# A change to a kernel

A Trainium2 kernel in raw Bass. Each change is traced through the code before it is run; then its result is given, and at the end why.

## The inputs

From the reference program:

~~~python
kernel_name = 'mk_conv_preact_d2_conv_nchw32_r2_99e93e'
_drawn_inputs = setup_inputs
def setup_inputs(seed: int=0):
    np.random.seed(seed)
    _w = jnp.asarray
    def _rec_inputs():
        import jax
        import jax.numpy as jnp
        _gk = jax.random.key(seed)
        x = -0.000125 + 0.9999 * jax.random.normal(jax.random.fold_in(_gk, 1), (16, 32, 128, 128), jnp.float32)
        return x
    x = _rec_inputs()
    def _L0_conv_setup():
        import jax, jax.numpy as jnp
        import numpy as np
        STRIDE = 1
        PADDING = 1
        key = jax.random.key(seed)
        k1, k2 = jax.random.split(key)
        x = jax.random.normal(k1, (16, 32, 128, 128), dtype=jnp.float32)
        weight = jax.random.normal(k2, (32, 32, 3, 3), dtype=jnp.float32) * 0.05
        threshold = jnp.array([0.04], dtype=jnp.float32)
        return {'x': x, 'weight': weight, 'threshold': threshold}
    _L0_conv_all = _L0_conv_setup()
    _L0_conv_in = {k: v for k, v in _L0_conv_all.items() if k in ('weight', 'threshold')}
    del _L0_conv_all
    def _L1_conv_setup():
        import jax, jax.numpy as jnp
        import numpy as np
        BS, CIN, COUT, H, W, K = (16, 32, 32, 112, 112, 5)
        key = jax.random.key(seed)
        k1, k2 = jax.random.split(key)
        img = jax.random.normal(k1, (BS, CIN, H, W), dtype=jnp.float32)
        kernel = jax.random.uniform(k2, (COUT, CIN, K, K), dtype=jnp.float32, minval=-0.1, maxval=0.1)
        bias = jnp.zeros((COUT,), dtype=jnp.float32)
        return {'img': img, 'kernel': kernel, 'bias': bias}
    _L1_conv_all = _L1_conv_setup()
    _L1_conv_in = {k: v for k, v in _L1_conv_all.items() if k in ('kernel', 'bias')}
    del _L1_conv_all
    return {'x': x, 'L0_conv_weight': _L0_conv_in['weight'], 'L0_conv_threshold': _L0_conv_in['threshold'], 'L1_conv_kernel': _L1_conv_in['kernel'], 'L1_conv_bias': _L1_conv_in['bias']}
def setup_inputs(seed=0):
    import zlib
    import numpy as np
    out = dict(_drawn_inputs(seed))
    spreads = {'L1_conv_bias': (0.0, 0.1)}
    factors = {}
    for name, (base, spread) in spreads.items():
        noise = np.random.default_rng([zlib.crc32(name.encode()), seed]).standard_normal(out[name].shape)
        drawn = base * np.exp(spread * noise) if base else spread * noise
        out[name] = jnp.asarray(drawn.astype(out[name].dtype))
    for name, factor in factors.items():
        out[name] = (out[name] * factor).astype(out[name].dtype)
    return out
~~~

## The kernel

This version passes the check below. Parts that the changes do not touch are left out, as marked.

~~~python
from contextlib import ExitStack
import concourse.bass as bass
import concourse.mybir as mybir
F32 = mybir.dt.float32
F16 = mybir.dt.float16
U32 = mybir.dt.uint32
ALU = mybir.AluOpType
ACT = mybir.ActivationFunctionType
AX = mybir.AxisListType
C = 32
Q = 4
P = Q * C
K3, K5 = 3, 5
GROUP = 2
EPS = 1e-5
BANKS = 4
LAG = 3
ALONE = 8
MEMBERS = Q * GROUP
T3, T5 = K3 * K3, K5 * K5
X3_BANK, X5_BANK = 0, 4
X_SLOTS, MID_SLOTS = 2, 5
XB_SLOTS, MB_SLOTS = 6, 3
PIECES = 2
PIX = 2.0 ** 7
WTOP = 2.0 ** 14
def two_blocks(nc, x, w3_dram, thr_dram, w5_dram, bias_dram, mix_dram, out):
    N, _, H, W = x.shape
    HALVES = 2 * N
    STEPS = HALVES + LAG
    PITCH = W + 4
    A = H // (2 * Q * Q)
    R3, R5 = A * Q + K3 - 1, A * Q + K5 - 1
    with ExitStack() as ctx:
        def sbuf(name, shape, dt=F32):
            return ctx.enter_context(nc.sbuf_tensor(name, shape, dt))
        def sem(name):
            return ctx.enter_context(nc.semaphore(name))
        mv_dram = nc.dram_tensor("mv_scratch", (N, P, 2, 2), F32, kind="Internal").ap()
        x_bands = sbuf("x_bands", [P, XB_SLOTS, R3, W])
        mid_bands = sbuf("mid_bands", [P, MB_SLOTS, R5, W])
        x_own = sbuf("x_own", [P, X_SLOTS, BANKS, A * W])
        mid = sbuf("mid", [P, MID_SLOTS, BANKS, A * W])
        conv_out = sbuf("conv_out", [P, BANKS, A * W])
        x3_hi = sbuf("x3_hi", [P, R3, PITCH], F16)
        x3_lo = sbuf("x3_lo", [P, R3, PITCH], F16)
        x5_hi = sbuf("x5_hi", [P, R5, PITCH], F16)
        x5_lo = sbuf("x5_lo", [P, R5, PITCH], F16)
        mix_in = sbuf("mix_in", [P, P + MEMBERS])
        mix, which = mix_in[:, 0:P], mix_in[:, P:P + MEMBERS]
# ... lines 51 to 58 left out
        sums = sbuf("sums", [P, 2, 2])
        gmean = sbuf("gmean", [P, 2])
        gvar = sbuf("gvar", [P, 2])
        root = sbuf("root", [P, 2])
        rinv = sbuf("rinv", [P, 2])
        newton = sbuf("newton", [P, 2])
        gscale = sbuf("gscale", [P, 2])
        nbias = sbuf("nbias", [P, 2])
        zeros = sbuf("zeros", [P, 2 * W])
        w3 = sbuf("w3", [P, T3, C])
        w5 = sbuf("w5", [P, T5, C])
        w3n = sbuf("w3n", [P, T3, C])
        s3_hi = sbuf("s3_hi", [P, T3, C], F16)
        s3_lo = sbuf("s3_lo", [P, T3, C], F16)
        s5_hi = sbuf("s5_hi", [P, T5, C], F16)
        s5_lo = sbuf("s5_lo", [P, T5, C], F16)
# ... lines 75 to 79 left out
        total = sbuf("total", [P, 2])
# ... lines 81 to 85 left out
        bound = sbuf("bound", [P, 2])
        power = sbuf("power", [P, 2])
        wfac = sbuf("wfac", [P, 2])
        unscale = sbuf("unscale", [P, 2])
        psum = ctx.enter_context(nc.psum_tensor("psum", [P, 8, A * W], F32))
        w3_loaded = sem("w3_loaded")
        thr_loaded = sem("thr_loaded")
        w_loaded = sem("w_loaded")
        w5_bounded = sem("w5_bounded")
        bias_loaded = sem("bias_loaded")
        w5_scaled = sem("w5_scaled")
        w5_hi_made = sem("w5_hi_made")
# ... lines 98 to 101 left out
        w5_split = sem("w5_split")
        x_bands_in = [sem(f"x_bands_in{n}") for n in range(XB_SLOTS)]
        mid_bands_in = [sem(f"mid_bands_in{n}") for n in range(MB_SLOTS)]
        x_own_in = [sem(f"x_own_in{n}") for n in range(X_SLOTS)]
# ... lines 106 to 124 left out
        hi3_done = sem("hi3_done")
# ... lines 126 to 133 left out
        scaled = sem("scaled")
# ... lines 135 to 146 left out
        def has3(s):
            return 0 <= s < HALVES
        def has5(s):
            return LAG <= s < HALVES + LAG
        def exchanged(s):
            if s == 2:
                return [("x", 2)]
            if not (LAG <= s < HALVES and s % 2):
                return []
            return [("mid", s // 2)] + ([("x", (s + 3) // 2)] if (s + 3) // 2 < N else [])
        EXCHANGES = [s for s in range(HALVES) if exchanged(s)]
        def exchange_number(s):
            return EXCHANGES.index(s) + 1
        LATE = HALVES - LAG - 1
        HALF_BANKS = BANKS // 2
        LAST = HALVES - 1
        LAST_GROUPS = (slice(HALF_BANKS, BANKS), slice(0, HALF_BANKS))
        def added_before(k, b):
            return BANKS * min(k, LATE) + HALF_BANKS * max(k - LATE, 0) + b
        def column(kind):
            return slice(0, 1) if kind == "x" else slice(1, 2)
        ROOTS = [("x", 0), ("x", 1), ("mid", 0)] + [stat for t in range(HALVES) for stat in exchanged(t)]
        MOVES = Q * Q + 2
        ON_SCALAR = range(1, LAG + 1)
        CLEARED = 4 + XB_SLOTS + 2 * MB_SLOTS
        def quad(q):
            return slice(q * C, (q + 1) * C)
        def own_rows(image, r, j):
            return image.rearrange("c (r i m j) w -> r j c (i m) w", r=2, i=BANKS, j=Q)[r, j]
        def as_rows(t, j, slot, banks=slice(0, BANKS)):
            return t[quad(j), slot, banks, :].rearrange("p i (m w) -> p (i m) w", w=W)
        def band(r, i, halo):
            first = A * Q * (BANKS * r + i) - halo
            return max(first, 0), min(first + A * Q + 2 * halo, H), max(-first, 0)
        def pad_rows(r, halo):
            return (0, slice(0, halo)) if r == 0 else (Q - 1, slice(A * Q + halo, A * Q + 2 * halo))
        def piece(h, i, j):
            first = A * i - (1 if j >= 2 and i else 0)
            last = A * (i + 1) + (1 if j < 2 and i + 1 < BANKS else 0)
            top = 2 + j + A * (first - A * i)
            return (mid_bands[quad(i), h % MB_SLOTS, top:top + A * (last - first - 1) + 1:A, :],
                    as_rows(mid, j, h % MID_SLOTS)[:, first:last, :])
        block = ctx.enter_context(nc.Block())
        @block.sync
        def _(sp):
            def load_own(h):
                for j in range(Q):
                    sp.dma_start(as_rows(x_own, j, h % X_SLOTS), own_rows(x[h // 2], h % 2, j),
                                 ).then_inc(x_own_in[h % X_SLOTS], 16)
            def store_out(k, banks, quads=range(Q)):
                for j in quads:
                    sp.dma_start(own_rows(out[k // 2], k % 2, j)[:, A * banks.start:A * banks.stop, :],
                                 as_rows(mid, j, k % MID_SLOTS, banks)).then_inc(out_stored[k % MID_SLOTS], 16)
            def load_bands(h):
                for i in range(Q):
                    y0, y1, at = band(h % 2, i, 1)
                    sp.dma_start(x_bands[quad(i), h % XB_SLOTS, at:at + y1 - y0, :], x[h // 2][:, y0:y1, :],
                                 ).then_inc(x_bands_in[h % XB_SLOTS], 16)
            def move_mid(h):
                sp.wait_ge(mid_made, PIECES * (h + 1))
                for i in range(Q):
                    for j in range(Q):
                        to, rows = piece(h, i, j)
                        sp.dma_start(to, rows).then_inc(mid_bands_in[h % MB_SLOTS], 16)
            def move_edges(n, source, to):
                sp.wait_ge(mid_made, PIECES * (2 * n + source + 1))
                for e in range(2):
                    if source < to:
                        sp.dma_start(mid_bands[quad(0), (2 * n + 1) % MB_SLOTS, e, :],
                                     mid[quad(2 + e), 2 * n % MID_SLOTS, BANKS - 1, (A - 1) * W:A * W],
                                     ).then_inc(mid_bands_in[(2 * n + 1) % MB_SLOTS], 16)
                    else:
                        sp.dma_start(mid_bands[quad(Q - 1), 2 * n % MB_SLOTS, 2 + A * Q + e, :],
                                     mid[quad(e), (2 * n + 1) % MID_SLOTS, 0, 0:W],
                                     ).then_inc(mid_bands_in[2 * n % MB_SLOTS], 16)
            for q in range(Q // 2):
                sp.dma_start(w3[quad(q), :, :], w3_dram.rearrange("i a b o -> i (a b) o")).then_inc(w3_loaded, 16)
            load_bands(0)
            load_bands(1)
            load_bands(2)
            for q in range(Q):
                sp.dma_start(w5[quad(q), :, :], w5_dram.rearrange("i a b o -> i (a b) o")).then_inc(w_loaded, 16)
            load_bands(3)
            load_own(0)
            load_own(1)
            sp.wait_ge(mid_made, PIECES)
            load_own(2)
            move_mid(0)
            move_edges(0, 1, 0)
            load_bands(4)
            load_own(3)
            move_edges(0, 0, 1)
            load_bands(5)
            move_mid(2)
            load_bands(6)
            load_bands(7)
            sp.wait_ge(a5_whole, 1)
            load_own(LAG + 1)
            move_edges(1, 1, 0)
            move_edges(1, 0, 1)
            move_mid(LAG)
            load_own(LAG + 2)
            load_bands(8)
            for s in range(LAG + 1, STEPS + 1):
                if has5(s - 1):
                    k = s - 1 - LAG
                    if k < LATE:
                        sp.wait_ge(out_added, BANKS * (k + 1))
                        store_out(k, slice(0, BANKS))
                    elif k == LAST:
                        for g, banks in enumerate(LAST_GROUPS):
                            sp.wait_ge(last_out, g + 1)
                            store_out(k, banks, range(Q // 2))
                    else:
                        sp.wait_ge(late_added, k - LATE + 1)
                        store_out(k, slice(HALF_BANKS, BANKS))
                        sp.wait_ge(out_added, added_before(k, HALF_BANKS))
                        store_out(k, slice(0, HALF_BANKS))
                if has3(s + XB_SLOTS - 1):
                    sp.wait_ge(norm1, s + 1)
                    load_bands(s + XB_SLOTS - 1)
                if has3(s):
                    if s % 2:
                        move_edges(s // 2, 1, 0)
                        move_edges(s // 2, 0, 1)
                    move_mid(s)
                    if has3(s + X_SLOTS):
                        load_own(s + X_SLOTS)
            for n in range(MID_SLOTS):
                sp.wait_ge(out_stored[n], 16 * Q * sum(1 if k < LATE else 2 for k in range(n, HALVES, MID_SLOTS)))
        @block.gpsimd
        def _(pool):
            for t in (x3_hi, x3_lo, x5_hi, x5_lo):
                nc.gpsimd.memset(t[:, :, 0:2], 0.0)
                nc.gpsimd.memset(t[:, :, PITCH - 2:PITCH], 0.0).then_inc(zeroed, 1)
            cleared = 4
            for n in range(XB_SLOTS):
                pool.wait_ge(zeroed, cleared)
                q, at = pad_rows(n % 2, 1)
                nc.gpsimd.memset(x_bands[quad(q), n, at, :], 0.0).then_inc(zeroed, 1)
                cleared += 1
            for n in range(MB_SLOTS):
                for r in range(2):
                    pool.wait_ge(zeroed, cleared)
                    q, at = pad_rows(r, 2)
                    nc.gpsimd.memset(mid_bands[quad(q), n, at, :], 0.0).then_inc(zeroed, 1)
                    cleared += 1
            pool.wait_ge(zeroed, CLEARED)
            pool.wait_ge(mid_made, PIECES * 2)
            for i in range(Q):
                for j in range(Q):
                    to, rows = piece(1, i, j)
                    pool.dma_start(to, rows).then_inc(mid1_moved, 16)
                if i == 1:
                    pool.wait_ge(w5_bounded, 1)
                    nc.gpsimd.tensor_scalar(w5[:, :, :], w5[:, :, :], wfac[:, 1:2], None, ALU.mult).then_inc(w5_scaled, 1)
                elif i == 2:
                    pool.wait_ge(w5_hi_made, 1)
                    nc.gpsimd.tensor_tensor(s5_lo[:, :, :], w5[:, :, :], s5_hi[:, :, :], ALU.subtract).then_inc(w5_split, 1)
            def add_out(k, b):
                pool.wait_ge(conv5_out, added_before(k, b + 1))
                m = mid[:, k % MID_SLOTS, b, :]
                nc.gpsimd.tensor_tensor(m, m, conv_out[:, b, :], ALU.add).then_inc(out_added, 1)
            for k in range(LAST):
                for b in range(BANKS if k < LATE else HALF_BANKS):
                    add_out(k, b)
                if k == LATE + 1:
                    pool.wait_ge(bias_loaded, 16 * Q)
                    pool.wait_ge(norm2, HALVES)
                    m = mid[:, LAST % MID_SLOTS, :, :]
                    nc.gpsimd.tensor_scalar(m, m, bias[:, 0:1], None, ALU.add).then_inc(bias_added, 1)
        @block.scalar
        def _(act):
            def take_root(stat):
                act.wait_ge(var_ready, ROOTS.index(stat) + 1)
                at = column(stat[0])
                nc.scalar.activation(root[:, at], gvar[:, at], ACT.Sqrt).then_inc(root_ready, 1)
            def high3(h):
                act.wait_ge(norm1, h + 1)
                if h:
                    act.wait_ge(high3_whole, h)
                nc.scalar.activation(x3_hi[:, :, 2:2 + W], x_bands[:, h % XB_SLOTS, :, :], ACT.Copy).then_inc(hi3_done, 1)
                act.drain().then_inc(x3_hi_go, 1)
            def high3_first():
                act.wait_ge(scale_known, 1)
                act.wait_ge(zeroed, CLEARED)
                nc.scalar.activation(x3_hi[:, :, 2:2 + W], x_bands[:, 0, :, :], ACT.Identity,
                                     bias=nbias[:, 0:1], scale=gscale[:, 0:1]).then_inc(act_scaled, 1)
                act.wait_ge(act_scaled, 1)
                q, at = pad_rows(0, 1)
                nc.scalar.activation(x3_hi[quad(q), at, 2:2 + W], zeros[quad(q), 0:W].rearrange("p (a w) -> p a w", w=W),
                                     ACT.Copy).then_inc(hi3_done, 1)
                act.drain().then_inc(x3_hi_go, 1)
            def high5_first():
                nonlocal by_scalar
                by_scalar += 1
                act.wait_ge(scale_known, 3)
                act.wait_ge(mid_bands_in[0], 16 * MOVES)
                nc.scalar.activation(x5_hi[:, :, 2:2 + W], mid_bands[:, 0, :, :], ACT.Identity,
                                     bias=nbias[:, 1:2], scale=gscale[:, 1:2]).then_inc(act_scaled, 1)
                act.wait_ge(act_scaled, by_scalar)
                q, at = pad_rows(0, 2)
                nc.scalar.activation(x5_hi[quad(q), at, 2:2 + W], zeros[quad(q), :].rearrange("p (a w) -> p a w", w=W),
                                     ACT.Copy).then_inc(hi5_done, 1)
            def high_w5():
                act.wait_ge(w5_scaled, 1)
                nc.scalar.activation(s5_hi[:, :, :], w5[:, :, :], ACT.Copy).then_inc(w5_hi_made, 1)
            def high5(k):
                act.wait_ge(norm2, k + 1)
                if k:
                    act.wait_ge(a5_whole, k)
                nc.scalar.activation(x5_hi[:, :, 2:2 + W], mid_bands[:, k % MB_SLOTS, :, :], ACT.Copy).then_inc(hi5_done, 1)
            def scale_by(which, v):
                nonlocal by_scalar
                by_scalar += 1
                at = slice(which, which + 1)
                nc.scalar.activation(v, v, ACT.Identity, bias=nbias[:, at], scale=gscale[:, at]).then_inc(act_scaled, 1)
                act.wait_ge(act_scaled, by_scalar)
            def normalize3(h):
                act.wait_ge(scale_known, 1 if h < 2 else 2)
                act.wait_ge(x_bands_in[h % XB_SLOTS], 16 * Q * (h // XB_SLOTS + 1))
                act.wait_ge(bn_x, BANKS * (h + 1))
                scale_by(0, x_bands[:, h % XB_SLOTS, :, :])
                q, at = pad_rows(h % 2, 1)
                nc.scalar.activation(x_bands[quad(q), h % XB_SLOTS, at, :],
                                     zeros[quad(q), 0:W].rearrange("p (a w) -> p a w", w=W), ACT.Copy).then_inc(norm1, 1)
            def normalize5(k):
                n = k % MB_SLOTS
                act.wait_ge(scale_known, 3 + k // 2)
                act.wait_ge(mid_bands_in[n], 16 * (MOVES * (k // MB_SLOTS + 1) - (Q * Q if n == 1 else 0)))
                if k == 1:
                    act.wait_ge(mid1_moved, 16 * Q * Q)
                scale_by(1, mid_bands[:, n, :, :])
                q, at = pad_rows(k % 2, 2)
                nc.scalar.activation(mid_bands[quad(q), n, at, :],
                                     zeros[quad(q), :].rearrange("p (a w) -> p a w", w=W), ACT.Copy).then_inc(norm2, 1)
            def take_conv5(k, b):
                if k == 0 and b == 0:
                    act.wait_ge(bias_loaded, 16 * Q)
                act.wait_ge(b5_whole, k + 1)
                if k:
                    act.wait_ge(out_added, added_before(k - 1, b + 1))
                nc.scalar.activation(conv_out[:, b, :], psum[:, X5_BANK + b, :], ACT.Identity,
                                     bias=bias[:, 0:1], scale=unscale[:, 1:2]).then_inc(conv5_out, 1)
            def spread_stats(s):
                e = exchange_number(s)
                act.wait_ge(mv_ready, e)
                act.dma_start(mv_dram[e - 1], mv[:, :, :]).then_inc(mv_out, 16)
            def gather_stats(s):
                e = exchange_number(s)
                act.wait_ge(mv_out, 16 * e)
                act.dma_start(every_mv[:, :, :, :].rearrange("p q k v -> p (q k v)"),
                              mv_dram[e - 1:e].rearrange("a q k v -> a (q k v)").to_broadcast([P, 4 * P]),
                              ).then_inc(mv_in, 16)
            act.dma_start(thr[:, :], thr_dram.rearrange("(a o) -> a o", a=1).to_broadcast([P, 1])).then_inc(thr_loaded, 16)
            for q in range(Q // 2, Q):
                act.dma_start(w3[quad(q), :, :], w3_dram.rearrange("i a b o -> i (a b) o")).then_inc(w3_loaded, 16)
            act.dma_start(mix_in[:, :], mix_dram).then_inc(mix_loaded, 16)
            for q in range(Q):
                act.dma_start(bias[quad(q), :], bias_dram.rearrange("(o a) -> o a", a=1)).then_inc(bias_loaded, 16)
            by_scalar = 1
            act.wait_ge(zeros_set, 1)
# ... lines 409 to 412 left out
            for s in range(STEPS + 1):
                gathered = exchanged(s - 1)
                if has5(s - 1) and s <= LAST + LAG:
                    k = s - 1 - LAG
                    for b in range(BANKS if k < LATE else HALF_BANKS):
                        take_conv5(k, b)
                if LATE + LAG < s <= LAST + LAG:
                    act.wait_ge(late_out, s - LATE - LAG)
                if s == LAG:
                    act.wait_ge(w5_split, 1)
                if has5(s):
                    act.drain().then_inc(x5_hi_go, 1)
                if s == LAG:
                    spread_stats(s - 1)
                if gathered:
                    gather_stats(s - 1)
                    for stat in gathered:
                        take_root(stat)
                if s == 0:
                    high3(1)
                    take_root(("x", 1))
                    normalize3(2)
                elif s == 1:
                    high3(2)
                    normalize3(3)
                elif s == 2:
                    high3(3)
                    high_w5()
                    take_root(("mid", 0))
                    high5_first()
                else:
                    if has5(s + 1):
                        normalize5(s + 1 - LAG)
                    if has3(s + 1):
                        high3(s + 1)
                    if has5(s + 1):
                        high5(s + 1 - LAG)
                if exchanged(s) and s >= LAG:
                    spread_stats(s)
            for g, banks in enumerate(LAST_GROUPS):
                act.wait_ge(last_out, g + 1)
                for j in range(Q // 2, Q):
                    act.dma_start(own_rows(out[LAST // 2], LAST % 2, j)[:, A * banks.start:A * banks.stop, :],
                                  as_rows(mid, j, LAST % MID_SLOTS, banks)).then_inc(out_stored[LAST % MID_SLOTS], 16)
        @block.vector
        def _(dve):
# ... lines 459 to 464 left out
            def own_step(ins):
                steps_w[0] += 1
                ins.then_inc(wchain, 1)
                dve.wait_ge(wchain, steps_w[0])
            def stat_step(ins):
                steps_g[0] += 1
                ins.then_inc(gstep, 1)
                dve.wait_ge(gstep, steps_g[0])
            def over_partitions(to, src):
                n = src.shape[1]
                own_step(nc.vector.tensor_copy(across[:, 0:n, :], src.unsqueeze(2).to_broadcast([P, n, C])))
                own_step(nc.vector.transpose(turned[:, 0:n, :].rearrange("p n c -> p (n c)"),
                                             across[:, 0:n, :].rearrange("p n c -> p (n c)")))
                own_step(nc.vector.tensor_reduce(to, turned[:, 0:n, :], AX.X, ALU.add))
            def largest(w, n):
                own_step(nc.vector.tensor_reduce(bound[:, n:n + 1], w[:, :, :].rearrange("p t o -> p (t o)"), AX.X,
                                                 ALU.max, apply_absolute_value=True))
            def power_of_two(n):
                at = slice(n, n + 1)
                own_step(nc.vector.tensor_scalar(power[:, at], total[:, at], 2.0 ** -100, None, ALU.max))
                own_step(nc.vector.tensor_scalar(power[:, at].bitcast(U32), power[:, at].bitcast(U32), 0x7F800000, None,
                                                 ALU.bitwise_and))
                own_step(nc.vector.reciprocal(wfac[:, at], power[:, at]))
                own_step(nc.vector.tensor_scalar(wfac[:, at], wfac[:, at], WTOP, None, ALU.mult))
            def undo_power(n):
                at = slice(n, n + 1)
                nc.vector.tensor_scalar(unscale[:, at], power[:, at], 1.0 / (WTOP * PIX), None, ALU.mult)
            def split_w3():
                own_step(nc.vector.tensor_scalar(w3n[:, :, :], w3n[:, :, :], wfac[:, 0:1], None, ALU.mult))
                own_step(nc.vector.tensor_copy(s3_hi[:, :, :], w3n[:, :, :]))
                nc.vector.tensor_tensor(s3_lo[:, :, :], w3n[:, :, :], s3_hi[:, :, :], ALU.subtract).then_inc(w3_go, 1)
            def setup3():
                dve.wait_ge(w3_loaded, 16 * Q)
# ... lines 498 to 513 left out
                undo_power(0)
            def stats_in(h, banks):
                dve.wait_ge(x_bands_in[h % XB_SLOTS], 16 * Q * (h // XB_SLOTS + 1))
                for b in banks:
                    rows = x_bands[:, h % XB_SLOTS, 1 + A * b:1 + A * (b + 1), :]
                    nc.vector.bn_stats(bn_in[:, h // 2 % 2, h % 2, b, :], rows.rearrange("p a w -> p (a w)")).then_inc(bn_x, 1)
            def aggregate(kind, n, told=None):
                if kind == "x":
                    dve.wait_ge(bn_x, BANKS * 2 * (n + 1))
                    src = bn_in[:, n % 2, :, :, :]
                else:
                    dve.wait_ge(bn_mid, BANKS * 2 * (n + 1))
                    src = bn_out[:, :, :, :]
                ins = nc.vector.bn_aggr(mv[:, 0 if kind == "x" else 1, :], src.rearrange("p r b k -> p (r b k)"))
                if told is not None:
                    ins.then_inc(told, 1)
            def set_apart(kind, n):
                at = 0 if kind == "x" else 1
                dve.wait_ge(bn_x if kind == "x" else bn_mid, BANKS * 2 * (n + 1))
                src = bn_in[:, n % 2, :, :, :] if kind == "x" else bn_out[:, :, :, :]
                stat_step(nc.vector.bn_aggr(mv[:, at, :], src.rearrange("p r b k -> p (r b k)")))
                dve.wait_ge(mix_loaded, 16)
                for v in range(2):
                    nc.vector.tensor_scalar(apart[:, v, :], which, mv[:, at, v:v + 1], None, ALU.mult).then_inc(apart_go, 1)
            def combine(stat):
                at = column(stat[0])
                dve.wait_ge(members_mixed, ROOTS.index(stat) + 1)
                stat_step(nc.vector.tensor_copy(members[:, :, :].rearrange("p v r -> p (v r)"), psum[:, X5_BANK, 0:2 * MEMBERS]))
                nc.vector.scalar_tensor_tensor(product[:, 0, 0:MEMBERS], members[:, 1, :], 1.0, ones[:, 0:MEMBERS],
                                               ALU.mult, ALU.mult, accum_out=sums[:, 0, at])
                stat_step(nc.vector.scalar_tensor_tensor(product[:, 1, 0:MEMBERS], members[:, 0, :], 1.0, ones[:, 0:MEMBERS],
                                                         ALU.mult, ALU.mult, accum_out=gmean[:, at]))
                stat_step(nc.vector.tensor_scalar(deviation[:, 0:MEMBERS], members[:, 0, :], float(MEMBERS), gmean[:, at],
                                                  ALU.mult, ALU.subtract))
                stat_step(nc.vector.scalar_tensor_tensor(product[:, 0, 0:MEMBERS], deviation[:, 0:MEMBERS], 1.0 / MEMBERS,
                                                         deviation[:, 0:MEMBERS], ALU.mult, ALU.mult,
                                                         accum_out=sums[:, 1, at]))
                nc.vector.scalar_tensor_tensor(gvar[:, at], sums[:, 0, at], EPS, sums[:, 1, at],
                                               ALU.add, ALU.add).then_inc(var_ready, 1)
            def group_stats(stat):
                at = column(stat[0])
                means, variances = every_mv[:, :, at.start, 0], every_mv[:, :, at.start, 1]
                nc.vector.scalar_tensor_tensor(product[:, 0, :], variances, 1.0, mix, ALU.mult, ALU.mult,
                                               accum_out=sums[:, 0, at])
                stat_step(nc.vector.scalar_tensor_tensor(product[:, 1, :], means, 1.0, mix, ALU.mult, ALU.mult,
                                                         accum_out=gmean[:, at]))
                stat_step(nc.vector.scalar_tensor_tensor(deviation[:, :], means, gmean[:, at], mix,
                                                         ALU.subtract, ALU.mult))
                stat_step(nc.vector.scalar_tensor_tensor(product[:, 0, :], deviation[:, :], float(Q * GROUP), deviation[:, :],
                                                         ALU.mult, ALU.mult, accum_out=sums[:, 1, at]))
                nc.vector.scalar_tensor_tensor(gvar[:, at], sums[:, 0, at], EPS, sums[:, 1, at],
                                               ALU.add, ALU.add).then_inc(var_ready, 1)
            def scale_of(stat):
                at = column(stat[0])
                dve.wait_ge(root_ready, ROOTS.index(stat) + 1)
                stat_step(nc.vector.reciprocal(rinv[:, at], root[:, at]))
                stat_step(nc.vector.tensor_tensor(newton[:, at], gvar[:, at], rinv[:, at], ALU.mult))
                stat_step(nc.vector.tensor_tensor(newton[:, at], newton[:, at], rinv[:, at], ALU.mult))
                stat_step(nc.vector.tensor_scalar(newton[:, at], newton[:, at], -0.5, 1.5, ALU.mult, ALU.add))
                stat_step(nc.vector.scalar_tensor_tensor(gscale[:, at], rinv[:, at], PIX, newton[:, at],
                                                         ALU.mult, ALU.mult))
                if stat[0] == "mid" or stat[1] < 2:
                    nc.vector.scalar_tensor_tensor(nbias[:, at], gmean[:, at], -1.0, gscale[:, at],
                                                   ALU.mult, ALU.mult).then_inc(scale_known, 1)
            def normalize3(h):
                dve.wait_ge(x_bands_in[h % XB_SLOTS], 16 * Q * (h // XB_SLOTS + 1))
                if h == 0:
                    dve.wait_ge(hi3_done, 1)
                v = x_bands[:, h % XB_SLOTS, :, :]
                nc.vector.tensor_scalar(v, v, gmean[:, 0:1], gscale[:, 0:1], ALU.subtract, ALU.mult).then_inc(scaled, 1)
                dve.wait_ge(scaled, h + 1 - (len(ON_SCALAR) if h else 0))
                q, at = pad_rows(h % 2, 1)
                pad = x_bands[quad(q), h % XB_SLOTS, at, :]
                if h:
                    nc.vector.memset(pad, 0.0).then_inc(norm1, 1)
                else:
                    nc.vector.memset(pad, 0.0).then_inc(first_cleared, 1)
                    dve.wait_ge(first_cleared, 1)
                    nc.vector.drain().then_inc(norm1, 1)
            def normalize5_first():
                dve.wait_ge(mid_bands_in[0], 16 * MOVES)
                dve.wait_ge(hi5_done, 1)
                v = mid_bands[:, 0, :, :]
                nc.vector.tensor_scalar(v, v, gmean[:, 1:2], gscale[:, 1:2], ALU.subtract, ALU.mult).then_inc(mid_scaled, 1)
                dve.wait_ge(mid_scaled, 1)
                q, at = pad_rows(0, 2)
                nc.vector.memset(mid_bands[quad(q), 0, at, :], 0.0).then_inc(first_cleared, 1)
                dve.wait_ge(first_cleared, 2)
                nc.vector.drain().then_inc(norm2, 1)
            def low3(h):
                dve.wait_ge(hi3_done, h + 1)
                if h:
                    dve.wait_ge(c3_whole, h)
                nc.vector.tensor_tensor(x3_lo[:, :, 2:2 + W], x_bands[:, h % XB_SLOTS, :, :], x3_hi[:, :, 2:2 + W],
                                        ALU.subtract).then_inc(x3_lo_go, 1)
            def low5(k):
                dve.wait_ge(hi5_done, k + 1)
                if k:
                    dve.wait_ge(b5_whole, k)
                nc.vector.tensor_tensor(x5_lo[:, :, 2:2 + W], mid_bands[:, k % MB_SLOTS, :, :], x5_hi[:, :, 2:2 + W],
                                        ALU.subtract).then_inc(x5_lo_go, 1)
            def take_conv3(h):
                if h >= MID_SLOTS:
                    dve.wait_ge(out_stored[h % MID_SLOTS], 16 * Q * (h // MID_SLOTS))
                dve.wait_ge(x_own_in[h % X_SLOTS], 16 * Q * (h // X_SLOTS + 1))
                dve.wait_ge(c3_whole, h + 1)
                each = BANKS // PIECES
                for p in range(PIECES):
                    at = slice(each * p, each * (p + 1))
                    nc.vector.scalar_tensor_tensor(mid[:, h % MID_SLOTS, at, :],
                                                   psum[:, X3_BANK + at.start:X3_BANK + at.stop, :], unscale[:, 0:1],
                                                   x_own[:, h % X_SLOTS, at, :], ALU.mult, ALU.add).then_inc(mid_made, 1)
                dve.drain().then_inc(bank3_go, 1)
            def stats_out(h):
                for b in range(BANKS):
                    dve.wait_ge(mid_made, PIECES * h + b * PIECES // BANKS + 1)
                    nc.vector.bn_stats(bn_out[:, h % 2, b, :], mid[:, h % MID_SLOTS, b, :]).then_inc(bn_mid, 1)
            def take_late(k):
                dve.wait_ge(b5_whole, k + 1)
                if k == LATE:
                    dve.wait_ge(bias_loaded, 16 * Q)
                    dve.wait_ge(out_added, BANKS * LATE)
                else:
                    dve.wait_ge(late_added, k - LATE)
                at = slice(HALF_BANKS, BANKS)
                nc.vector.tensor_scalar(conv_out[:, at, :], psum[:, X5_BANK + at.start:X5_BANK + at.stop, :],
                                        unscale[:, 1:2], bias[:, 0:1], ALU.mult, ALU.add).then_inc(late_out, 1)
            def add_late(k):
                dve.wait_ge(late_out, k - LATE + 1)
                m = mid[:, k % MID_SLOTS, HALF_BANKS:BANKS, :]
                nc.vector.tensor_tensor(m, m, conv_out[:, HALF_BANKS:BANKS, :], ALU.add).then_inc(late_added, 1)
            setup3()
            stats_in(0, range(BANKS))
            stats_in(1, range(BANKS))
            set_apart("x", 0)
            dve.drain().then_inc(bank3_go, 1)
            combine(("x", 0))
            scale_of(("x", 0))
            stats_in(2, range(BANKS))
            dve.wait_ge(zeroed, CLEARED)
            normalize3(0)
            low3(0)
            stats_in(3, range(BANKS))
            set_apart("x", 1)
            dve.wait_ge(w_loaded, 16 * Q)
            largest(w5, 1)
            take_conv3(0)
            low3(1)
            combine(("x", 1))
            scale_of(("x", 1))
            stats_out(0)
            take_conv3(1)
            low3(2)
            over_partitions(total[:, 1:2], bound[:, 1:2])
            power_of_two(1)
            undo_power(1)
            nc.vector.drain().then_inc(w5_bounded, 1)
            stats_out(1)
            set_apart("mid", 0)
            take_conv3(2)
            combine(("mid", 0))
            scale_of(("mid", 0))
            low3(LAG)
            normalize5_first()
            low5(0)
            stats_in(4, range(BANKS))
            stats_in(5, range(BANKS))
            aggregate("x", 2, mv_ready)
            stats_out(2)
            stats_in(2 * LAG, range(BANKS))
            stats_in(2 * LAG + 1, range(BANKS))
            dve.wait_ge(mv_in, 16)
            group_stats(("x", 2))
            scale_of(("x", 2))
            normalize3(LAG + 1)
# ... lines 689 to 693 left out
            for s in range(LAG + 1, STEPS):
# ... lines 695 to 708 left out
                if s % 2:
                    for h in (s + 3, s + 4):
                        if has3(h):
                            stats_in(h, range(BANKS))
                if has3(s):
                    take_conv3(s)
# ... lines 715 to 723 left out
            for at in LAST_GROUPS:
                m = mid[:, LAST % MID_SLOTS, at, :]
                nc.vector.scalar_tensor_tensor(m, psum[:, X5_BANK + at.start:X5_BANK + at.stop, :], unscale[:, 1:2], m,
                                               ALU.mult, ALU.add).then_inc(last_out, 1)
        @block.tensor
        def _(pe):
            def columns(k, part=slice(None)):
                for dx in sorted(range(k), key=lambda d: abs(d - k // 2))[part]:
                    x0 = 2 - k // 2 + dx
                    yield dx, x0, max(0, 2 - x0), min(W, W + 2 - x0)
            def pairs(w, src, k, bank, start=False, every=None, part=slice(None)):
                for dx, x0, c0, c1 in columns(k, part):
                    for dy in range(1, k):
# ... lines 737 to 749 left out
            def singles(w, src, k, bank):
                for dx, x0, c0, c1 in columns(k):
                    for i in range(Q):
                        for j in range(Q):
                            dy = 0 if j % 2 == 0 else k - 1
                            at = dx * k + k - 1 - dy
                            ins = nc.tensor.matmul(
                                psum[quad(j), bank + i, :].rearrange("p (a w) -> p a w", a=A)[:, :, c0:c1], w[quad(i), at, :],
                                src[quad(i), j + dy:j + dy + A * (A - 1) + 1:A, x0 + c0:x0 + c1],
                                start=False, stop=True, skip_group_check=True, tile_position=(i * C, j * C))
                return ins
            def pairs3_high():
                pe.wait_ge(bank3_go, 1)
                pe.wait_ge(x3_hi_go, 1)
                pairs(s3_hi, x3_hi, K3, X3_BANK, start=True, every=x3_hi_go)
                pairs(s3_lo, x3_hi, K3, X3_BANK, every=bank3_go)
            def pairs3_low():
                pe.wait_ge(x3_lo_go, 1)
                pairs(s3_hi, x3_lo, K3, X3_BANK, every=x3_lo_go)
            def singles3():
                singles(s3_hi, x3_hi, K3, X3_BANK)
                singles(s3_lo, x3_hi, K3, X3_BANK).then_inc(high3_whole, 1)
                singles(s3_hi, x3_lo, K3, X3_BANK).then_inc(c3_whole, 1)
            def singles5():
                pe.wait_ge(x5_lo_go, 1)
                singles(s5_hi, x5_lo, K5, X5_BANK)
                singles(s5_hi, x5_hi, K5, X5_BANK)
                singles(s5_lo, x5_hi, K5, X5_BANK).then_inc(a5_whole, 1)
            def pairs5_low():
                pairs(s5_hi, x5_lo, K5, X5_BANK, every=x5_lo_go).then_inc(b5_whole, 1)
            def mix_members(stat):
                pe.wait_ge(apart_go, 2 * (ROOTS.index(stat) + 1))
                nc.tensor.matmul(psum[:, X5_BANK, 0:2 * MEMBERS], mix, apart[:, :, :].rearrange("p v r -> p (v r)"),
                                 start=True, stop=True).then_inc(members_mixed, 1)
            def keep_warm(n):
                for _ in range(n):
                    nc.tensor.matmul(psum[:, X5_BANK + 3, :], warm[:, 0:P], warm[:, :], start=True, stop=True)
# ... lines 787 to 853 left out
_INS = ["x", "L0_conv_weight", "L0_conv_threshold", "L1_conv_kernel", "L1_conv_bias"]
def kernel(**inputs):
# ... lines 856 to 860 left out
    for name in _INS:
# ... lines 862 to 865 left out
        args.append(nc.dram_tensor(name + "_dram", a.shape, mybir.dt.from_np(a.dtype), kind="ExternalInput").ap())
# ... lines 867 to 869 left out
    which = (member[:, None] == np.arange(MEMBERS)[None, :]).astype(np.float32)
    mix = np.ascontiguousarray(np.concatenate([mix, which], axis=1))
    arrays["mix_dram"] = mix
    args.append(nc.dram_tensor("mix_dram", mix.shape, F32, kind="ExternalInput").ap())
    shape = arrays["x_dram"].shape
    args.append(nc.dram_tensor("out_dram", shape, F32, kind="ExternalOutput").ap())
# ... lines 876 to 878 left out
~~~

## The check

Each version is built for the chip and then run in the instruction-level simulator with its race detector on. The run must end, and the outputs must be finite and agree with the reference within bounds. A version can fail by a data race, a semaphore race, a deadlock, NaN or inf, wrong values, a read of memory that it has not written, or a refusal by the build. The simulator fills memory that was never written with NaN and refuses most reads of bytes that still belong to an earlier tile.

## Change 1, to the kernel above

~~~diff
--- before.py
+++ after.py
@@ -21,7 +21,9 @@
 X3_BANK, X5_BANK = 0, 4
 X_SLOTS, MID_SLOTS = 2, 5
 XB_SLOTS, MB_SLOTS = 6, 3
+SPARE = 4
 PIECES = 2
+IN_FLIGHT = 3
 PIX = 2.0 ** 7
 WTOP = 2.0 ** 14
 def two_blocks(nc, x, w3_dram, thr_dram, w5_dram, bias_dram, mix_dram, out):
@@ -189,22 +191,33 @@
         block = ctx.enter_context(nc.Block())
         @block.sync
         def _(sp):
-            def load_own(h):
+            def landed(i, before, before_base, own, own_base):
+                if i < IN_FLIGHT:
+                    sp.wait_ge(before, 16 * (before_base + Q - IN_FLIGHT + i + 1))
+                else:
+                    sp.wait_ge(own, 16 * (own_base + i + 1 - IN_FLIGHT))
+            def load_own(h, behind=None):
                 for j in range(Q):
+                    if behind is not None:
+                        landed(j, *behind, x_own_in[h % X_SLOTS], Q * (h // X_SLOTS))
                     sp.dma_start(as_rows(x_own, j, h % X_SLOTS), own_rows(x[h // 2], h % 2, j),
                                  ).then_inc(x_own_in[h % X_SLOTS], 16)
             def store_out(k, banks, quads=range(Q)):
                 for j in quads:
                     sp.dma_start(own_rows(out[k // 2], k % 2, j)[:, A * banks.start:A * banks.stop, :],
                                  as_rows(mid, j, k % MID_SLOTS, banks)).then_inc(out_stored[k % MID_SLOTS], 16)
-            def load_bands(h):
+            def load_bands(h, behind=None):
                 for i in range(Q):
+                    if behind is not None:
+                        landed(i, *behind, x_bands_in[h % XB_SLOTS], Q * (h // XB_SLOTS))
                     y0, y1, at = band(h % 2, i, 1)
                     sp.dma_start(x_bands[quad(i), h % XB_SLOTS, at:at + y1 - y0, :], x[h // 2][:, y0:y1, :],
                                  ).then_inc(x_bands_in[h % XB_SLOTS], 16)
-            def move_mid(h):
+            def move_mid(h, paced=False):
                 sp.wait_ge(mid_made, PIECES * (h + 1))
                 for i in range(Q):
+                    if paced and i > 1:
+                        sp.wait_ge(mid_bands_in[h % MB_SLOTS], 16 * Q * (i - 1))
                     for j in range(Q):
                         to, rows = piece(h, i, j)
                         sp.dma_start(to, rows).then_inc(mid_bands_in[h % MB_SLOTS], 16)
@@ -222,24 +235,25 @@
             for q in range(Q // 2):
                 sp.dma_start(w3[quad(q), :, :], w3_dram.rearrange("i a b o -> i (a b) o")).then_inc(w3_loaded, 16)
             load_bands(0)
-            load_bands(1)
-            load_bands(2)
+            load_bands(1, (x_bands_in[0], 0))
             for q in range(Q):
+                landed(q, x_bands_in[1], 0, w_loaded, 0)
                 sp.dma_start(w5[quad(q), :, :], w5_dram.rearrange("i a b o -> i (a b) o")).then_inc(w_loaded, 16)
-            load_bands(3)
-            load_own(0)
-            load_own(1)
+            load_bands(2, (w_loaded, 0))
+            load_bands(3, (x_bands_in[2], 0))
+            load_own(0, (x_bands_in[3], 0))
+            load_own(1, (x_own_in[0], 0))
             sp.wait_ge(mid_made, PIECES)
-            load_own(2)
-            move_mid(0)
+            load_own(2, (x_own_in[1], 0))
+            move_mid(0, paced=True)
             move_edges(0, 1, 0)
-            load_bands(4)
-            load_own(3)
+            load_bands(4, (mid_bands_in[0], MOVES - Q))
+            load_own(3, (x_bands_in[4], 0))
             move_edges(0, 0, 1)
-            load_bands(5)
-            move_mid(2)
-            load_bands(6)
-            load_bands(7)
+            load_bands(5, (x_own_in[1], Q))
+            move_mid(2, paced=True)
+            load_bands(6, (mid_bands_in[2], Q * Q - Q))
+            load_bands(7, (x_bands_in[0], Q))
             sp.wait_ge(a5_whole, 1)
             load_own(LAG + 1)
             move_edges(1, 1, 0)
@@ -292,17 +306,15 @@
                     nc.gpsimd.memset(mid_bands[quad(q), n, at, :], 0.0).then_inc(zeroed, 1)
                     cleared += 1
             pool.wait_ge(zeroed, CLEARED)
+            pool.wait_ge(w5_bounded, 1)
+            nc.gpsimd.tensor_scalar(w5[:, :, :], w5[:, :, :], wfac[:, 1:2], None, ALU.mult).then_inc(w5_scaled, 1)
+            pool.wait_ge(w5_hi_made, 1)
+            nc.gpsimd.tensor_tensor(s5_lo[:, :, :], w5[:, :, :], s5_hi[:, :, :], ALU.subtract).then_inc(w5_split, 1)
             pool.wait_ge(mid_made, PIECES * 2)
             for i in range(Q):
                 for j in range(Q):
                     to, rows = piece(1, i, j)
                     pool.dma_start(to, rows).then_inc(mid1_moved, 16)
-                if i == 1:
-                    pool.wait_ge(w5_bounded, 1)
-                    nc.gpsimd.tensor_scalar(w5[:, :, :], w5[:, :, :], wfac[:, 1:2], None, ALU.mult).then_inc(w5_scaled, 1)
-                elif i == 2:
-                    pool.wait_ge(w5_hi_made, 1)
-                    nc.gpsimd.tensor_tensor(s5_lo[:, :, :], w5[:, :, :], s5_hi[:, :, :], ALU.subtract).then_inc(w5_split, 1)
             def add_out(k, b):
                 pool.wait_ge(conv5_out, added_before(k, b + 1))
                 m = mid[:, k % MID_SLOTS, b, :]
@@ -430,6 +442,7 @@
                         take_root(stat)
                 if s == 0:
                     high3(1)
+                    high_w5()
                     take_root(("x", 1))
                     normalize3(2)
                 elif s == 1:
@@ -437,7 +450,6 @@
                     normalize3(3)
                 elif s == 2:
                     high3(3)
-                    high_w5()
                     take_root(("mid", 0))
                     high5_first()
                 else:
@@ -577,13 +589,11 @@
                                                    ALU.mult, ALU.mult).then_inc(scale_known, 1)
             def normalize3(h):
                 dve.wait_ge(x_bands_in[h % XB_SLOTS], 16 * Q * (h // XB_SLOTS + 1))
-                if h == 0:
-                    dve.wait_ge(hi3_done, 1)
-                v = x_bands[:, h % XB_SLOTS, :, :]
-                nc.vector.tensor_scalar(v, v, gmean[:, 0:1], gscale[:, 0:1], ALU.subtract, ALU.mult).then_inc(scaled, 1)
+                v = x_bands[:, h % XB_SLOTS if h else SPARE, :, :]
+                nc.vector.tensor_scalar(v, x_bands[:, h % XB_SLOTS, :, :], gmean[:, 0:1], gscale[:, 0:1], ALU.subtract, ALU.mult).then_inc(scaled, 1)
                 dve.wait_ge(scaled, h + 1 - (len(ON_SCALAR) if h else 0))
                 q, at = pad_rows(h % 2, 1)
-                pad = x_bands[quad(q), h % XB_SLOTS, at, :]
+                pad = x_bands[quad(q), h % XB_SLOTS if h else SPARE, at, :]
                 if h:
                     nc.vector.memset(pad, 0.0).then_inc(norm1, 1)
                 else:
@@ -604,7 +614,7 @@
                 dve.wait_ge(hi3_done, h + 1)
                 if h:
                     dve.wait_ge(c3_whole, h)
-                nc.vector.tensor_tensor(x3_lo[:, :, 2:2 + W], x_bands[:, h % XB_SLOTS, :, :], x3_hi[:, :, 2:2 + W],
+                nc.vector.tensor_tensor(x3_lo[:, :, 2:2 + W], x_bands[:, h % XB_SLOTS if h else SPARE, :, :], x3_hi[:, :, 2:2 + W],
                                         ALU.subtract).then_inc(x3_lo_go, 1)
             def low5(k):
                 dve.wait_ge(hi5_done, k + 1)
@@ -646,17 +656,21 @@
             stats_in(0, range(BANKS))
             stats_in(1, range(BANKS))
             set_apart("x", 0)
+            dve.wait_ge(w_loaded, 16 * Q)
+            largest(w5, 1)
             dve.drain().then_inc(bank3_go, 1)
             combine(("x", 0))
             scale_of(("x", 0))
-            stats_in(2, range(BANKS))
             dve.wait_ge(zeroed, CLEARED)
             normalize3(0)
+            over_partitions(total[:, 1:2], bound[:, 1:2])
+            power_of_two(1)
+            undo_power(1)
             low3(0)
+            nc.vector.drain().then_inc(w5_bounded, 1)
+            stats_in(2, range(BANKS))
             stats_in(3, range(BANKS))
             set_apart("x", 1)
-            dve.wait_ge(w_loaded, 16 * Q)
-            largest(w5, 1)
             take_conv3(0)
             low3(1)
             combine(("x", 1))
@@ -664,10 +678,6 @@
             stats_out(0)
             take_conv3(1)
             low3(2)
-            over_partitions(total[:, 1:2], bound[:, 1:2])
-            power_of_two(1)
-            undo_power(1)
-            nc.vector.drain().then_inc(w5_bounded, 1)
             stats_out(1)
             set_apart("mid", 0)
             take_conv3(2)
~~~

### Trace

1. Hunks in order.
 - New constants `SPARE = 4` and `IN_FLIGHT = 3`.
 - SP gains `landed`, which waits on partial counts of `x_bands_in`, `x_own_in`, `w_loaded` and `mid_bands_in`. `load_own` and `load_bands` take `behind`, and `move_mid` takes `paced`.
 - The SP prologue is paced, and w5 now loads before bands 2.
 - Pool does the w5 scale and the `s5_lo` subtract before the sixteen `mid1_moved` DMAs.
 - ACT runs `high_w5` at s=0 instead of s=2.
 - DVE `normalize3(0)` reads x_bands slot 0, writes slot 4 and drops its `hi3_done` wait. `low3(0)` reads slot 4.
 - DVE moves `largest(w5, 1)`, `over_partitions`, `power_of_two`, `undo_power` and the `w5_bounded` drain earlier, and `stats_in(2)` later.
 - Parts of kernel, pairs and setup3 are not printed, nor is the PE schedule.

2. Can a `landed` count be unreachable?
 - `load_bands(1, (x_bands_in[0], 0))`: i=0,1,2 wait for 16*(4-3+i+1) = 32, 48, 64. Four DMAs give 64. At i=3 it waits own `x_bands_in[1]` >= 16, and three are already issued.
 - w5: 32, 48, 64 on `x_bands_in[1]`, then `w_loaded` >= 16.
 - Bands 2, bands 3, own 0 and own 1 have the same form with bases 0.
 - `load_own(2, (x_own_in[1], 0))`: 32 to 64, then own `x_own_in[0]` >= 16*(4+1) = 80, with seven issued by then.
 All are reachable.

3. The later prologue counts.
 - `move_mid(0, paced=True)`: i=2 waits 64 with 8 DMAs issued, i=3 waits 128 with 12 issued.
 - `move_edges(0, 1, 0)` adds two, making MOVES = 18. `load_bands(4, (mid_bands_in[0], 14))` waits 256, 272, 288, and 18*16 = 288, so this is exactly met.
 - `load_own(3)`: 32 to 64 on `x_bands_in[4]`, then 80 on `x_own_in[1]`. `load_bands(5, (x_own_in[1], 4))` waits 96, 112, 128, and eight loads give 128.
 - `load_bands(6, (mid_bands_in[2], 12))` waits 224, 240, 256, and sixteen moves give 256. `load_bands(7, (x_bands_in[0], 4))` waits 96 to 128, which is met by bands 0 and 6.
 The steady loop passes neither argument and is unchanged.

4. Does a partial wait make a semaphore race? `x_bands_in[0] >= 32` is issued with four 16-increments outstanding, all from the SP queue. The Trainium skill's DMA page warns that with DMAs sharing one semaphore, an intermediate count does not say which one landed. So the count must not be used as proof that a named piece has arrived. Each `landed` wait and each `paced` wait precedes only an SP DMA issue. The next DMA writes another slot or quadrant, or for w5 another tensor, and none reads the bytes counted. Every data consumer still uses a full count: `16 * Q * (h // XB_SLOTS + 1)`, `w_loaded, 16 * Q`, `16 * MOVES`. Memory order is therefore not damaged. Whether a strict detector objects to the pacing waits themselves stays the residual risk: completion order among those DMAs is not promised, though all increments come from one queue.

5. Could a later reuse of a semaphore satisfy an earlier full wait? Bands 6 increment `x_bands_in[0]`, but SP has passed `mid_made >= 6` by then, after all slot-0 waits of h=0. `load_own(2)` follows `mid_made >= 2`, hence follows the wait in `take_conv3(0)`. `load_own(3)` follows `mid_made >= 4` from the edge move, hence follows `take_conv3(1)`. Closed by those waits.

6. SPARE slot 4: who else touches it? Pool zeroes its pad, and DVE waits `zeroed, CLEARED` before `normalize3(0)`. The whole slot is then written from slot 0, which is filled by bands 0 plus its zeroed pad row, so nothing unwritten is read. The pad of h=0 is quad 0 row 0, and slot 4 is even too, so the memset leaves exactly the zero row h=4 needs. `low3(0)` follows the `scaled` and `first_cleared` waits. Shapes are equal, and slot 4 < 6.

7. `load_bands(4)` overwrites slot 4. It needs `mid_made >= 2`. That comes from `take_conv3(0)` after `c3_whole`, which PE raises in `singles3` after the low-part work gated by `x3_lo_go`, the completion increment of `low3(0)`. The spare's last read is complete before the load.

8. The dropped `hi3_done` wait protected ACT's read of slot 0 against the in-place write. DVE now only reads slot 0, so the two reads may overlap. Does bands 6 still wait for ACT's read? `low3(0)` waits `hi3_done, 1`, raised after `act_scaled`, and the chain to `mid_made` follows. DVE's own read is closed by the `scaled` wait. `norm1` still gets one increment each for h=0 and h=1, and `high3(1)` asks for 2.

9. w5 chain on DVE. `largest(w5, 1)` follows `w_loaded, 64`. SP reaches those loads with only DMA counts behind it, so DVE cannot block it. `bound[:, 1:2]` is written under `own_step`, and `over_partitions` reads it later. `across` and `turned` are shared with setup3, but on one engine with each step awaited. `wfac` column 1 is ready before the drain that raises `w5_bounded`.

10. Is `undo_power(1)` visible to ACT's `take_conv5`? It has no increment, but the drain after `low3(0)` follows it. `w5_bounded` leads Pool to `w5_scaled`, and ACT waits for that in `high_w5`. Closed.

11. Does ACT's early `high_w5` deadlock? ACT waits `w5_scaled`; Pool needs `CLEARED` and `w5_bounded`; DVE needs `low3(0)`, hence `hi3_done >= 1` from `high3_first`. That lies before `high3(1)`, which itself needs `hi3_done` position 1's work on PE and `norm1 >= 2`. The code calling `high3_first` is not printed. Pool's `w5_hi_made` wait is then met by ACT without any `mid_made`. No cycle.

12. Pool's mid1 DMAs come after `w5_hi_made`. ACT's `normalize5(1)` still waits `mid1_moved, 256`, in a later trip, and Pool's remaining wait is `mid_made >= 4` from DVE. DVE's `take_conv3(1)` needs `low3(1)`, hence `high3(1)`, which is before `high_w5`. Its root for x,1 comes after `high_w5`, which is met as above. `s5_lo` reads `s5_hi` after `w5_hi_made`; the s=LAG wait on `w5_split` remains for PE.

13. `stats_in(2)` moved: ACT `normalize3(2)` waits `bn_x >= 12`. DVE issues it after `w5_bounded`, with no wait on ACT's later work. Stats for x,0 use `bn_x >= 8`. `set_apart("x", 1)` still sees 16. Bands 2 and 3 precede SP's first `mid_made` wait.

14. Weighing: counts, lifetimes and values all close. The riskiest new access is the write to slot 4, closed by `sp.wait_ge(mid_made, PIECES)` ahead of `load_bands(4)`. The riskiest construct is the partial DMA count, which serves only as pacing. A pass is forecast, with a semaphore race as the main alternative.

Verdict before the run: it passes the check (chance of passing: 66 in 100).

### Result

The version failed with a semaphore race.

~~~text
SemaphoreRace: SP (I-59) waits for semaphore $112 x_bands_in0 >= 32, which can be met by SP (I-54) (incremented it to 16), SP (I-55) (incremented it to 32) and also by SP (I-56) (incremented it to 48), SP (I-57) (incremented it to 64): on hardware the wait may pass after either.
~~~

## Trying a fix

Step 4 raised this. `landed` makes I-59 wait for 32 on `x_bands_in0` with the four DMAs of `load_bands(0)`, I-54 to I-57, all outstanding, so I-56 or I-57 can meet it. A wait must count every increment issued; the `own` waits and paced `move_mid` break that too.

~~~diff
--- before.py
+++ after.py
@@ -193,8 +193,8 @@
         def _(sp):
             def landed(i, before, before_base, own, own_base):
-                if i < IN_FLIGHT:
-                    sp.wait_ge(before, 16 * (before_base + Q - IN_FLIGHT + i + 1))
-                else:
-                    sp.wait_ge(own, 16 * (own_base + i + 1 - IN_FLIGHT))
+                if i == 0:
+                    sp.wait_ge(before, 16 * (before_base + Q))
+                elif i == IN_FLIGHT:
+                    sp.wait_ge(own, 16 * (own_base + i))
             def load_own(h, behind=None):
                 for j in range(Q):
@@ -218,5 +218,5 @@
                 for i in range(Q):
                     if paced and i > 1:
-                        sp.wait_ge(mid_bands_in[h % MB_SLOTS], 16 * Q * (i - 1))
+                        sp.wait_ge(mid_bands_in[h % MB_SLOTS], 16 * Q * i)
                     for j in range(Q):
                         to, rows = piece(h, i, j)
~~~

Each pacing wait now asks for everything issued on its semaphore: 64 then 48 in the first loads, 112 on reused slots, 288 after the edge move, 128 and 192 in `move_mid`. Later increments follow the wait on SP. The limit of three stays. All counts are reachable and wait only on DMAs already issued, so no cycle arises. What weighs against it is a second fault in the moved w5 work or slot 4, hidden by the first. Chance of passing: 85 in 100.

The patched version passed the check.

The pass confirms that full counts clear the race, and no second fault showed; no chip ran it. The patch cures the fault but gives up the rolling window: `landed` now waits, before a load's first DMA, for everything issued on its `before` semaphore and, before the fourth, for the load's own first three. A paced `move_mid` waits before quads 2 and 3 for every DMA that it has issued. "A wait must count every increment issued" is too strong: an increment ordered after the wait, or after the counted increments, is safe.

## Why change 1 failed

For a wait on at least a count of the increments of DMAs in flight, an increment left uncounted is safe only if it is ordered after the wait or after the increments counted. The uncounted increments of `load_bands(0)` have neither order: all four DMAs are issued before I-59, and the Trainium skill's DMA page says that completion is not FIFO per issuing engine. Before the change, SP's prologue had no wait on these load semaphores, and consumers asked for full totals. In the printed code the partial waits gate only further SP issues. An early pass on a chip would loosen pacing without corrupting data (chip not run).

The trace in hindsight. Step 4 went wrong. It stated the deciding fact, that "an intermediate count does not say which one landed", then judged only memory damage and left "whether a strict detector objects" as residual risk. The check lists a semaphore race as a failure of its own, apart from a data race, and applies it to a wait that only paces issue.

Step 4 also took comfort in "all increments come from one queue". That orders issue, and the DMA page denies that it orders completion. Step 14 repeated the error with "serves only as pacing".

The counts in steps 2 and 3 hold: they show that the waits are reachable, which is a different question from which DMAs meet them. The patched version keeps the moved w5 work and the spare slot as they were, and it passed.

To carry over. When a change adds a wait on a semaphore that several DMAs in flight increment, compare its value with the total issued so far. A smaller value is a semaphore race for this checker when an increment left out is ordered neither after the wait nor after those counted, even if the wait only paces issue.
